# A change to a kernel

A Trainium2 kernel in raw Bass for eight cores. Each change is traced through the code before it is run; then its result is given, and at the end why.

## The inputs

From the reference program:

~~~python
kernel_name = 'mk_prb_d1_jaxref_2048_6486e7'
def setup_inputs(seed: int = 0):
    np.random.seed(seed)
    _w = jnp.asarray
    def _L0_attn_setup():
        import jax, jax.numpy as jnp
        import numpy as np
        D_MODEL = 2048
        NUM_HEADS = 16
        NUM_GROUPS = 4
        HEAD_DIM = D_MODEL // NUM_HEADS
        ROPE_THETA = 10000.0
        def apply_rope(x):
            B, S, H, Dh = x.shape
            inv_freq = 1.0 / ROPE_THETA ** (jnp.arange(0, Dh, 2, dtype=jnp.float32) / Dh)
            pos = jnp.arange(S, dtype=jnp.float32)
            ang = pos[:, None] * inv_freq[None, :]
            cos = jnp.cos(ang)[None, :, None, :]
            sin = jnp.sin(ang)[None, :, None, :]
            x1 = x[..., 0::2]
            x2 = x[..., 1::2]
            r1 = x1 * cos - x2 * sin
            r2 = x1 * sin + x2 * cos
            return jnp.stack([r1, r2], axis=-1).reshape(B, S, H, Dh)
        key = jax.random.key(seed)
        kx, kq, kk, kv, ko = jax.random.split(key, 5)
        B, S = (4, 4096)
        x = jax.random.normal(kx, (B, S, D_MODEL), dtype=jnp.float32)
        init = 0.02
        Wq = jax.random.normal(kq, (D_MODEL, D_MODEL), dtype=jnp.float32) * init
        Wk = jax.random.normal(kk, (D_MODEL, D_MODEL), dtype=jnp.float32) * init
        Wv = jax.random.normal(kv, (D_MODEL, D_MODEL), dtype=jnp.float32) * init
        Wo = jax.random.normal(ko, (D_MODEL, D_MODEL), dtype=jnp.float32) * init
        return {'x': x, 'Wq': Wq, 'Wk': Wk, 'Wv': Wv, 'Wo': Wo}
    _L0_attn_in = _L0_attn_setup()
    def _L0_ffn_setup():
        import jax, jax.numpy as jnp
        import numpy as np
        DIM = 2048
        HID = 5632
        ZERO_POINT = 128.0
        def _qlinear(x, wq, scale):
            W = (wq.astype(jnp.float32) - ZERO_POINT) * scale[:, None]
            return jnp.einsum('bsd,hd->bsh', x, W)
        key = jax.random.key(seed)
        ks = jax.random.split(key, 7)
        B, S = (4, 2048)
        sg = jax.random.uniform(ks[1], (HID,)) * (0.02 / np.sqrt(DIM)) + 0.0001
        su = jax.random.uniform(ks[3], (HID,)) * (0.02 / np.sqrt(DIM)) + 0.0001
        sd = jax.random.uniform(ks[5], (DIM,)) * (0.02 / np.sqrt(HID)) + 0.0001
        return {'x': jax.random.normal(ks[0], (B, S, DIM), dtype=jnp.float32), 'wq_gate': jax.random.randint(ks[2], (HID, DIM), 0, 256, dtype=jnp.int32), 's_gate': sg, 'wq_up': jax.random.randint(ks[4], (HID, DIM), 0, 256, dtype=jnp.int32), 's_up': su, 'wq_down': jax.random.randint(ks[6], (DIM, HID), 0, 256, dtype=jnp.int32), 's_down': sd}
    _L0_ffn_in = _L0_ffn_setup()
    _d = {
        "L0_attn_x": _L0_attn_in["x"],
        "L0_attn_Wq": _L0_attn_in["Wq"],
        "L0_attn_Wk": _L0_attn_in["Wk"],
        "L0_attn_Wv": _L0_attn_in["Wv"],
        "L0_attn_Wo": _L0_attn_in["Wo"],
        "L0_ffn_wq_gate": _L0_ffn_in["wq_gate"],
        "L0_ffn_s_gate": _L0_ffn_in["s_gate"],
        "L0_ffn_wq_up": _L0_ffn_in["wq_up"],
        "L0_ffn_s_up": _L0_ffn_in["s_up"],
        "L0_ffn_wq_down": _L0_ffn_in["wq_down"],
        "L0_ffn_s_down": _L0_ffn_in["s_down"],
    }
    _x0 = _d["L0_attn_x"]
    _d["L0_attn_x"] = jax.random.normal(jax.random.fold_in(jax.random.key(seed), 1), (2, 8192, 2048), dtype=_x0.dtype)
    del _x0
    return _d
~~~

## The kernel

This version passes the check below. Parts that the changes do not touch are left out, as marked.

~~~python
import numpy as np
import contextlib
import ml_dtypes
import concourse.bass as bass
import concourse.mybir as mybir
from concourse.bass_utils import run_bass_kernel_spmd
F32 = mybir.dt.float32
BF16 = mybir.dt.bfloat16
U8 = mybir.dt.uint8
AF = mybir.ActivationFunctionType
ALU = mybir.AluOpType
AX = mybir.AxisListType
D = 2048
HID = 5632
NH = 16
T = 2048
CH = 1024
NCH = 2
NGRP = CH // 8
NBAT = NGRP // 4
PERM = [(h % 4) * 4 + h // 4 for h in range(NH)]
RSQ = 0.08838834764831845
EPS = 1e-5
SHIFT = -8.0
KB = 1024
GP = (7, 7, 8)
GOFF = (0, 7, 14)
EARLY = 4
X1A, X2B, DAB, S1, SA, SB, S2 = range(7)
D1, D7, D2, D5, D6 = range(5)
class Unit:
    def __init__(self, kind, c, u, i, nj):
        self.kind = kind
        self.c = c
        self.u = u
        self.i = i
        self.nj = nj
        self.ct = -1
        self.mat = self.pr = self.g = self.j = self.op = 0
        self.ld = 0
# ... lines 41 to 44 left out
    ct = 0
    def unit(kind, c, nj):
        un = Unit(kind, c, len(units), n[kind], nj)
        n[kind] += 1
        units.append(un)
        queue = (kind in ("qkv", "wo"), un.u % 2)
        loaded[queue] = loaded.get(queue, 0) + 1
        un.ld = loaded[queue]
        return un
# ... lines 54 to 73 left out
def build_program():
    nc = bass.Bass("TRN2", target_bir_lowering=False)
    dx = nc.dram_tensor("x", [T, D], F32, kind="ExternalInput").ap()
    dwq = nc.dram_tensor("wq", [8, 128, 4096], BF16, kind="ExternalInput").ap()
    dwk = nc.dram_tensor("wk", [8, 128, 4096], BF16, kind="ExternalInput").ap()
    dwv = nc.dram_tensor("wv", [8, 128, 4096], BF16, kind="ExternalInput").ap()
    dwo = nc.dram_tensor("wo", [8, 128, 4096], BF16, kind="ExternalInput").ap()
    dwg = nc.dram_tensor("wg", [22, 128, 4096], U8, kind="ExternalInput").ap()
    dwu = nc.dram_tensor("wu", [22, 128, 4096], U8, kind="ExternalInput").ap()
    dwd = nc.dram_tensor("wd", [8, 128, 11264], U8, kind="ExternalInput").ap()
    dsg = nc.dram_tensor("sg", [44, 128], F32, kind="ExternalInput").ap()
    dsu = nc.dram_tensor("su", [44, 128], F32, kind="ExternalInput").ap()
    dsd = nc.dram_tensor("sd", [16, 128], F32, kind="ExternalInput").ap()
    deye = nc.dram_tensor("eye", [128, 128], F32, kind="ExternalInput").ap()
    dmskt = nc.dram_tensor("mskt", [128, 512], BF16, kind="ExternalInput").ap()
    dy = nc.dram_tensor("y", [T, D], F32, kind="ExternalOutput").ap()
    scr = nc.dram_tensor("scr", [NCH, 8, 128, 2048], F32).ap()
    xnd = nc.dram_tensor("xnd", [CH, D], BF16).ap()
    BASE = 17408
    names = {}
    def at(name, shape, dt, o):
        k = names[name] = names.get(name, 0) + 1
        return nc.alloc_sbuf_tensor_at(f"{name}_{k}", shape, dt, offset=BASE + int(o))
    X7 = at("X7", [128, 7 * 4096], BF16, 0)
    R1, R2, R3 = 56 * KB, 88 * KB, 120 * KB
    Kb = at("Kb", [128, 16384], BF16, R1)
    AT = [at("att", [128, 512], BF16, R1 + 28 * KB + 1024 * k) for k in range(4)]
    YT = [at("yt", [128, 1024], BF16, R1 + 28 * KB + 2048 * k) for k in range(2)]
    xbuf = [at("xbuf", [128, 2048], F32, R1 + 8 * KB * k) for k in range(4)]
    Qb = at("Qb", [128, 16384], BF16, R2)
    xn_b = [at("xn_b", [128, 2048], BF16, R2 + 4 * KB * k) for k in range(4)]
    TX = [at("TX", [128, 8192], BF16, o) for o in (R2 + 16 * KB, R3 + 16 * KB)]
    ACTP = [at("actp", [128, 3584], BF16, (R1 if j < 4 else R2) + 7 * KB * (j % 4)) for j in range(8)]
    Vb = at("Vb", [128, 16384], BF16, R3)
    xb1 = [at("xb1", [128, 2048], F32, R3 + 8 * KB * k) for k in range(2)]
    xn1 = [at("xn1", [128, 2048], BF16, R3 + 16 * KB + 4 * KB * k) for k in range(2)]
    asum = at("asum", [128, 12288], BF16, R3)
    ASUM = {SB: 0, SA: 4096, DAB: 8192}
    ST = [at("st", [128, 2048], F32, R3 + 8 * KB * k) for k in range(2)]
    STW = [at("stw", [128, 2048], F32, o) for o in (R3 + 24 * KB, 194 * KB)]
    RAW = [at("raw", [128, 4096], BF16, (152 + 8 * k) * KB) for k in range(2)]
    DF = [at("wdf", [128, 5120], BF16, (168 + 10 * k) * KB) for k in range(2)]
    SNAP = [at("snap", [128, 512], F32, (188 + 2 * k) * KB) for k in range(3)]
    EB = [at("e_b", [128, 512], BF16, 194 * KB + 1024 * k) for k in range(4)]
    G = at("gate", [128, 2048], BF16, 194 * KB)
    TMP = at("acttmp", [128, 1024], BF16, 198 * KB)
    VT = [at("vt", [128, 576], BF16, 200 * KB + 1152 * k) for k in range(3)]
    OT = [at("outT", [128, 2048], BF16, (194 + 4 * k) * KB) for k in range(2)]
    m = 200 * KB + 3 * 1152
    def ata(name, shape, dt, nbytes):
        nonlocal m
        m = (m + 63) // 64 * 64
        t = at(name, shape, dt, m)
        m += nbytes
        return t
# ... lines 129 to 133 left out
    suT = ata("suT", [128, 44], F32, 192)
# ... lines 135 to 145 left out
    p0 = nc.alloc_psum_tensor("p0", [128, 512], F32)
    p1 = nc.alloc_psum_tensor("p1", [128, 512], F32)
    p2 = nc.alloc_psum_tensor("p2", [128, 512], F32)
    p3 = nc.alloc_psum_tensor("p3", [128, 512], F32)
    ps = nc.alloc_psum_tensor("ps", [128, 2048], F32)
    BA, BB, BC, BF = p0[:], p1[:], p2[:], p3[:]
    def sideb(k):
        return ps[:].bitcast(BF16)[:, k * 1024:(k + 1) * 1024]
    stx = contextlib.ExitStack()
    def sem(name):
        return stx.enter_context(nc.semaphore(name))
# ... lines 157 to 162 left out
    s_xt = sem("s_xt")
    s_raw = [sem(f"s_raw{k}") for k in range(2)]
    s_r8 = [sem(f"s_r8{k}") for k in range(2)]
    s_do = [sem(f"s_do{k}") for k in range(2)]
    s_acc = [sem(f"s_acc{k}") for k in range(2)]
    s_scr = [sem(f"s_scr{k}") for k in range(2)]
    s_vt = [sem(f"s_vt{k}") for k in range(3)]
    s_at = [sem(f"s_at{k}") for k in range(4)]
# ... lines 171 to 185 left out
    p_prod = sem("p_prod")
    v_df = sem("v_df")
    a_ct = sem("a_ct")
    a_sn = sem("a_sn")
    v_c = sem("v_c")
    a_qe = sem("a_qe")
    a_we = sem("a_we")
    a_g = sem("a_g")
    v_a = sem("v_a")
    v_as = sem("v_as")
# ... lines 196 to 206 left out
    v_at = sem("v_at")
    DST = [Qb, Kb, Vb]
    DW = [dwq, dwk, dwv]
    UNITS = schedule()
    PER = len(UNITS) // NCH
    QKV = 24
    EF0 = QKV
    WO0 = QKV + 2 * EARLY
    FZ0 = PER - 8
    TILES = (0, 4, 1, 5, 2, 6, 3, 7)
    SC_AT = (2, 4, 6, 7)
    AV_AT = {4: (1, 3, 5, 6), 5: (1, 3, 5, 6, 7)}
    AV_N = (4, 5, 4, 5, 4, 5, 5)
    AV_0 = (0, 4, 9, 13, 18, 22, 27)
    def batch(n):
        return n // 2 + 16 * (n % 2)
    def scores_of(un, m):
        if un.kind == "qkv" and un.mat == 2 and m in SC_AT:
            return 4 * un.pr + SC_AT.index(m)
        return None
    def av_of(un, m):
        k = un.u - un.c * PER - EF0
        if 0 <= k < len(AV_N) and m in AV_AT[AV_N[k]]:
            return AV_0[k] + AV_AT[AV_N[k]].index(m)
        return None
    def view(t, off, dims):
        row = t[:].ap[0][0]
        return bass.AP(t, off, [[row, 128]] + dims)
    def operand(un, name, j):
        if un.kind in ("qkv", "gate", "up"):
            return X7[:, (name * 8 + j) * 512:(name * 8 + j + 1) * 512]
        if un.kind == "wo":
            if name in ASUM:
                return asum[:, ASUM[name] + j * 512:ASUM[name] + (j + 1) * 512]
            return quarter(name)[:, j]
        return act(name, j)
    def quarter(name):
        o = {X1A: 0, S2: 64, S1: 8192, X2B: 8192 + 64}[name]
        return view(Qb, o, [[8, 8], [128, 64], [1, 8]])
    def act(name, j):
        return ACTP[j][:, name * 512:(name + 1) * 512]
    def block(un, k, j):
        o = (k * un.nj + j) * 128
        return RAW[un.u % 2][:, o:o + 128]
    def diff(un, k, j):
        o = (k * un.nj + j) * 128
        return DF[un.u % 2][:, o:o + 128]
    def qkv_dst(un, b, tb):
        ob = 2 * un.pr + b
        slot = PERM[ob] if un.mat == 0 else ob
        return DST[un.mat][:].rearrange("p (g s i) -> p g s i", s=NH, i=8)[:, tb * 64:(tb + 1) * 64, slot, :]
    def by8(ap):
        return ap.rearrange("p (g i) -> p g i", i=8)
    def issue_x(e, k, half):
        if k >= 4:
            e.wait_ge(a_xn, 2 * (k - 3))
        rows = TILES[k] * 128 + 64 * half
        e.dma_start(xbuf[k % 4][64 * half:64 * half + 64, :], dx[rows:rows + 64, :]).then_inc(s_x[k % 4], 16)
    def sync_program(e):
        def load_raw(un):
            u = un.u
            if u >= 2:
                e.wait_ge(v_df, 2 * (u - 2) + 2)
                e.wait_ge(p_prod, 7 * (u - 2) + 2)
            src = DW[un.mat][un.pr] if un.kind == "qkv" else dwo[un.op]
            e.dma_start(RAW[u % 2][:], src).then_inc(s_raw[u % 2], 16)
        def turn_v(c, n):
            t = NBAT * c + n
            if n >= 3:
                e.wait_ge(p_av, t - 2)
            else:
                e.wait_ge(v_one, c + 1)
            b = batch(n)
            e.dma_start_transpose(view(VT[n % 3], 0, [[144, 4], [1, 128]]),
                                  Vb[:, b * 512:(b + 1) * 512]).then_inc(s_vt[n % 3], 16)
        def turn_a(c, n):
            e.wait_ge(a_at, NBAT * c + n + 1)
            b = batch(n)
            e.dma_start_transpose(view(Qb, b * 512, [[128, 4], [1, 128]]), AT[n % 4][:]).then_inc(s_at[n % 4], 16)
        def store_partial(un):
            k = un.op % 2
            e.wait_ge(a_we, 2 * un.i + 2)
            e.wait_ge(v_c, 5 * un.u + 5)
            e.dma_start(scr[un.c, un.op], STW[k][:]).then_inc(s_do[k], 16)
        def load_last(un):
            k = un.op % 2
            e.wait_ge(s_acc[0], 16 * 8 * (un.c + 1))
            e.wait_ge(s_acc[1], 16 * 8 * (un.c + 1))
            if un.op >= 2:
                e.wait_ge(v_f, 4 * (un.i - 1))
            e.dma_start(ST[k][:], scr[un.c, un.op]).then_inc(s_scr[k], 16)
        def turn_rows():
            e.wait_ge(p_prod, 7 * FZ0)
            e.wait_ge(s_xn[0], 16 * 4)
            e.wait_ge(s_xn[1], 16 * 4)
            e.wait_ge(s_do[0], 16 * 4)
            for t, o, r, q in ((X7, X1A * 4096, 0, 0), (TX[1], 0, 512, 0), (X7, X2B * 4096, 512, 1024),
                               (TX[1], 4096, 0, 1024)):
                e.dma_start_transpose(view(t, o, [[512, 8], [1, 512]]), xnd[r:r + 512, q:q + 1024]).then_inc(s_xt, 16)
        for c in range(NCH):
# ... lines 307 to 319 left out
            for n in range(3):
                turn_v(c, n)
            for n in range(NBAT):
                if n == 28:
                    load_raw(UNITS[base + WO0])
                turn_a(c, n)
                if n + 3 < NBAT:
                    turn_v(c, n + 3)
            load_raw(UNITS[base + WO0 + 1])
            for k in range(8):
                if k + 2 < 8:
                    load_raw(UNITS[base + WO0 + k + 2])
# ... lines 332 to 342 left out
    def gpsimd_program(e):
# ... lines 344 to 348 left out
        def load_row(i):
            if i >= 2:
                e.wait_ge(a_xn, 2 * (8 + i - 1))
            rows = CH + 128 * i
            e.dma_start(xb1[i % 2][:], dx[rows:rows + 128, :]).then_inc(s_x1[i % 2], 16)
        def store_row(i):
            e.wait_ge(a_xn, 2 * (8 + i + 1))
            e.dma_start(xnd[128 * i:128 * i + 128, :], xn1[i % 2][:]).then_inc(s_xn[i % 2], 16)
        def copy_rows(k):
            e.dma_start(dy[128 * k:128 * k + 128, :], dx[128 * k:128 * k + 128, :]).then_inc(s_yx, 16)
        def load_raw(un):
            u = un.u
            e.wait_ge(v_df, 2 * (u - 2) + 2)
            e.wait_ge(p_prod, 7 * (u - 2) + 2)
            if un.kind == "gate":
                src = dwg[GOFF[un.g] + un.j]
            elif un.kind == "up":
                src = dwu[GOFF[un.g] + un.j]
            else:
                src = dwd[un.op][:, GOFF[un.g] * 512:(GOFF[un.g] + un.nj) * 512]
            e.dma_start(RAW[u % 2][:, 0:un.nj * 512], src).then_inc(s_r8[u % 2], 16)
        def add_partial(un):
            k = un.op % 2
            e.wait_ge(a_f, 4 * un.i + 4)
            if un.op == 0 and un.g == 0:
                e.wait_ge(s_do[0], 16 * 4 * (un.c + 1))
                e.wait_ge(s_do[1], 16 * 4 * (un.c + 1))
            if un.op == 0 and un.g == 1:
                e.wait_ge(s_acc[0], 16 * (8 * un.c + 4))
                e.wait_ge(s_acc[1], 16 * (8 * un.c + 4))
            e.dma_start(scr[un.c, un.op], ST[k][:], accum_op=ALU.add).then_inc(s_acc[k], 16)
        def add_out(un):
            if un.c == 0 and un.op == 0:
                e.wait_ge(s_yx, 16 * 16)
            for h in range(2):
                e.wait_ge(a_yt, 2 * un.i + h + 1)
                rows = dy[un.c * CH + h * 512:un.c * CH + (h + 1) * 512, :].rearrange("(j p) cc -> p j cc", p=128)
                e.dma_start(rows[:, :, un.op * 256:(un.op + 1) * 256],
                            YT[h][:].rearrange("p (j cc) -> p j cc", j=4), accum_op=ALU.add).then_inc(s_y[h], 16)
        for c in range(NCH):
            base = c * PER
            if c == 0:
                e.wait_ge(a_xn, 2 * 8)
                load_row(0)
                load_row(1)
                for i in range(8):
                    store_row(i)
                    copy_rows(2 * i)
                    copy_rows(2 * i + 1)
                    if i + 2 < 8:
                        load_row(i + 2)
            for k in range(EF0, PER):
# ... lines 401 to 403 left out
                    load_raw(UNITS[base + k + 1])
                if k + 2 < PER and UNITS[base + k + 2].ct >= 0:
                    load_raw(UNITS[base + k + 2])
                if un.kind == "fa":
                    add_partial(un)
                if un.kind == "fz" and un.op > 0:
                    add_out(UNITS[base + k - 1])
            add_out(UNITS[base + PER - 1])
    def tensor_program(e):
        def wait_b(w):
            if w.kind == "qkv":
                e.wait_ge(a_qe, 2 * w.i + 1)
            elif w.kind == "wo":
                e.wait_ge(a_we, 2 * w.i + 1)
            elif w.kind == "gate":
                e.wait_ge(a_g, 4 * w.i + 1)
            elif w.kind == "up":
                e.wait_ge(v_a, 4 * w.i + 1)
            elif w.kind == "fa":
                e.wait_ge(a_f, 4 * w.i + 1)
            else:
                e.wait_ge(v_f, 4 * w.i + 1)
        def wait_c(w):
            if w.kind == "qkv":
                e.wait_ge(a_qe, 2 * w.i + 2)
            elif w.kind == "wo":
                e.wait_ge(a_we, 2 * w.i + 2)
            elif w.kind == "gate":
                e.wait_ge(a_g, 4 * w.i + 2)
            elif w.kind == "up":
                e.wait_ge(v_a, 4 * w.i + 2)
            elif w.kind == "fa":
                e.wait_ge(a_f, 4 * w.i + 2)
            else:
                e.wait_ge(v_f, 4 * w.i + 2)
        def product(un, bank, weights, k, name, first):
            for j in range(un.nj):
                ins = e.matmul(bank, weights(un, k, j), operand(un, name, j),
                               start=(first and j == 0), stop=(j == un.nj - 1), skip_group_check=True)
            ins.then_inc(p_prod, 1)
        def scores(c, n):
            t = NBAT * c + n
            b = batch(n)
            if n == 0:
                last = UNITS[c * PER + 15]
                e.wait_ge(a_qe, 2 * last.i + 2)
                e.wait_ge(v_c, 5 * last.u + 5)
            if n >= 4:
                e.wait_ge(a_exp, t - 3)
            bank = ps[:, (n % 4) * 512:(n % 4 + 1) * 512]
            for j in range(4):
                g = b * 4 + j
                ins = e.matmul(bank[:, j * 128:(j + 1) * 128], Kb[:, g * 128:(g + 1) * 128],
                               Qb[:, g * 128:(g + 1) * 128], start=True, stop=True, skip_group_check=True)
            ins.then_inc(p_sc, 1)
# ... lines 459 to 473 left out
        def beside(un, m):
            n = scores_of(un, m)
            if n is not None:
                scores(un.c, n)
            n = av_of(un, m)
            if n is not None:
                with_v(un.c, n)
        def unit(un):
# ... lines 482 to 488 left out
                else:
                    e.wait_ge(s_xt, 16 * 4)
                e.wait_ge(v_xs, 12 * (un.c + 1))
            if un.kind == "wo" and un.op == 0:
                e.wait_ge(v_at, 10 * (un.c + 1))
            if un.kind in ("fa", "fz") and un.op == 0:
                e.wait_ge(v_as, 3 * (22 * un.c + GOFF[un.g] + GP[un.g]))
            if w is not None:
                wait_b(w)
            if un.ct >= 0:
                e.wait_ge(a_ct, un.ct + 1)
            else:
                e.wait_ge(s_raw[u % 2], 16 * un.ld)
            product(un, BB, block, 0, SB, True)
            beside(un, 1)
            if w is not None:
                wait_c(w)
            product(un, BC, block, 3, SA, True)
            beside(un, 2)
            if w is not None:
                e.wait_ge(v_c, 5 * w.u + 4)
            e.wait_ge(v_df, 2 * u + 1)
            product(un, BA, diff, D1, DAB, True)
            beside(un, 3)
            e.wait_ge(a_sn, 3 * u + 1)
            e.wait_ge(v_df, 2 * u + 2)
            product(un, BB, diff, D5, X2B, False)
            beside(un, 4)
            if un.kind == "fz" and un.op > 0:
                transposes(UNITS[u - 1])
            e.wait_ge(a_sn, 3 * u + 2)
            product(un, BC, diff, D2, X1A, False)
            beside(un, 5)
            e.wait_ge(a_sn, 3 * u + 3)
            product(un, BA, diff, D7, S2, False)
            beside(un, 6)
            product(un, BF, diff, D6, S1, False)
            beside(un, 7)
        def transposes(un):
            ot = OT[un.op % 2]
            e.wait_ge(v_f, 4 * un.i + 4)
            for h, tiles in ((0, (2, 1)), (1, (0, 3))):
                if un.op >= 2:
                    e.wait_ge(a_yt, 2 * (un.i - 2) + h + 1)
                bank = sideb(2 * (un.op % 2) + h)
                for j in range(4):
                    for b in range(2):
                        o = tiles[b] * 512 + j * 128
                        ins = e.transpose(bank[:, j * 256 + b * 128:j * 256 + (b + 1) * 128], ot[:, o:o + 128], eye_b[:])
                ins.then_inc(p_tp, 1)
# ... lines 539 to 562 left out
        for un in UNITS:
# ... lines 564 to 566 left out
    def vector_program(e):
# ... lines 568 to 580 left out
        def mask(c, n):
            t = NBAT * c + n
            b = batch(n)
            if t == 0:
                e.wait_ge(s_msk, 16)
            e.wait_ge(a_exp, t + 1)
            e.tensor_tensor(Qb[:, b * 512:(b + 1) * 512], EB[n % 4][:], mkt[:], ALU.min).then_inc(v_pm, 1)
        def inverse(c, n):
            t = NBAT * c + n
            e.wait_ge(p_av, t + 1)
            if n >= 3:
                e.wait_ge(a_at, t - 2)
            e.reciprocal(ri4[:, (n % 3) * 4:(n % 3) * 4 + 4],
                         view(ps, (n % 2) * 1024 + 128, [[256, 4]])).then_inc(v_ri, 1)
        def attn_sums(c, q):
            def part(name):
                o = {X1A: 0, S2: 64, S1: 8192, X2B: 8192 + 64}[name] + 32 * q * 128
                return view(Qb, o, [[8, 8], [128, 32], [1, 8]])
            def dst(name):
                return view(asum, ASUM[name] + 256 * q, [[512, 8], [8, 32], [1, 8]])
            for k in range(4):
                e.wait_ge(s_at[k], 16 * (8 * c + 4 * (q + 1)))
            if q == 0:
                for k in range(3):
                    e.wait_ge(s_vt[k], 16 * (c + 1) * len(range(k, NBAT, 3)))
            else:
                e.wait_ge(p_av, NBAT * (c + 1))
            e.tensor_tensor(dst(SB), part(S1), part(X2B), ALU.add).then_inc(v_at, 1)
            e.tensor_tensor(dst(SA), part(X1A), part(S2), ALU.add).then_inc(v_at, 1)
            e.tensor_tensor(dst(DAB), part(X1A), part(X2B), ALU.subtract).then_inc(v_at, 1)
            n = 10 * c + 5 * q
            e.wait_ge(v_at, n + 2)
            e.tensor_tensor(part(S2), part(S2), part(X2B), ALU.add).then_inc(v_at, 1)
            e.tensor_tensor(part(S1), part(S1), part(X1A), ALU.add).then_inc(v_at, 1)
        def stats(n, buf):
            sl = n % 4
            for j in range(4):
                ins = e.bn_stats(bn6[:, 24 * sl + 6 * j:24 * sl + 6 * j + 6], buf[:, 512 * j:512 * (j + 1)])
            ins.then_inc(v_bn, 1)
            e.wait_ge(v_bn, n + 1)
            e.bn_aggr(mv2[:, 2 * sl:2 * sl + 2], bn6[:, 24 * sl:24 * sl + 24]).then_inc(v_agg, 1)
        def scale_of(n):
            sl = n % 4
            e.wait_ge(a_std, n + 1)
            e.reciprocal(rstd[:, sl:sl + 1], stdt[:, sl:sl + 1]).then_inc(v_rc, 1)
            e.wait_ge(v_rc, n + 1)
            e.tensor_scalar(nmr[:, sl:sl + 1], mv2[:, 2 * sl:2 * sl + 1], rstd[:, sl:sl + 1], -1.0,
                            ALU.mult, ALU.mult).then_inc(v_nmr, 1)
        def sums(c, q):
            col = q * 128
            tx = view(TX[c], col, [[4096, 2], [512, 8], [1, 128]])
            e.tensor_tensor(view(X7, S1 * 4096 + col, [[4096, 2], [512, 8], [1, 128]]), tx,
                            view(X7, X1A * 4096 + col, [[0, 2], [512, 8], [1, 128]]), ALU.add).then_inc(v_xs, 1)
            e.tensor_tensor(view(X7, SB * 4096 + col, [[4096, 2], [512, 8], [1, 128]]), tx,
                            view(X7, X2B * 4096 + col, [[0, 2], [512, 8], [1, 128]]), ALU.add).then_inc(v_xs, 1)
            e.tensor_tensor(view(X7, DAB * 4096 + col, [[512, 8], [1, 128]]),
                            view(X7, X1A * 4096 + col, [[512, 8], [1, 128]]),
                            view(X7, X2B * 4096 + col, [[512, 8], [1, 128]]), ALU.subtract).then_inc(v_xs, 1)
# ... lines 639 to 649 left out
        def beside(un, m):
            n = scores_of(un, m)
            if n is not None:
                mask(un.c, n)
            n = av_of(un, m)
            if n is not None:
                inverse(un.c, n)
        def unit(un):
# ... lines 658 to 709 left out
            if un.kind == "fz":
                e.scalar_tensor_tensor(ot[:, 512:1024], BC, sdT[:, o1:o1 + 1], st[:, 512:1024],
                                       ALU.mult, ALU.add).then_inc(v_f, 1)
            if un.kind == "wo":
                if un.op >= 2:
                    e.wait_ge(s_do[un.op % 2], 16 * (i // 2))
            beside(un, 5)
            e.wait_ge(p_prod, 7 * u + 6)
            e.wait_ge(v_c, 5 * u + 2)
            if un.kind == "qkv":
                e.tensor_tensor(qkv_dst(un, 0, 0), by8(s3[:]), by8(BA), ALU.add).then_inc(v_c, 1)
            elif un.kind == "wo":
                e.tensor_tensor(STW[un.op % 2][:, 1024:1536], s3[:], BA, ALU.add).then_inc(v_c, 1)
            else:
                e.tensor_tensor(s3[:], s3[:], BA, ALU.add).then_inc(v_c, 1)
            if un.kind == "up":
                e.wait_ge(v_c, 5 * u + 4)
                e.scalar_tensor_tensor(act(X1A, un.j), s3[:], suT[:, h0:h0 + 1], G[:, 1024:1536],
                                       ALU.mult, ALU.mult).then_inc(v_a, 1)
            if un.kind == "fz":
                e.wait_ge(v_c, 5 * u + 4)
                e.scalar_tensor_tensor(ot[:, 1024:1536], s3[:], sdT[:, o0:o0 + 1], st[:, 1024:1536],
                                       ALU.mult, ALU.add).then_inc(v_f, 1)
            beside(un, 6)
            e.wait_ge(p_prod, 7 * u + 7)
            e.wait_ge(v_c, 5 * u + 3)
            if un.kind == "qkv":
                e.tensor_tensor(qkv_dst(un, 1, 1), by8(s1[:]), by8(BF), ALU.add).then_inc(v_c, 1)
            elif un.kind == "wo":
                e.tensor_tensor(STW[un.op % 2][:, 1536:2048], s1[:], BF, ALU.add).then_inc(v_c, 1)
            else:
                e.tensor_tensor(s1[:], s1[:], BF, ALU.add).then_inc(v_c, 1)
            if un.kind == "up":
                e.wait_ge(v_c, 5 * u + 5)
                e.scalar_tensor_tensor(act(X2B, un.j), s1[:], suT[:, h1:h1 + 1], G[:, 1536:2048],
                                       ALU.mult, ALU.mult).then_inc(v_a, 1)
                e.wait_ge(v_a, 4 * i + 4)
                a = ACTP[un.j]
                tmp = view(TMP, 0, [[512, 2], [1, 512]])
                e.tensor_tensor(view(a, S1 * 512, [[512, 2], [1, 512]]), tmp,
                                view(a, X1A * 512, [[0, 2], [1, 512]]), ALU.add).then_inc(v_as, 1)
                e.tensor_tensor(view(a, SB * 512, [[512, 2], [1, 512]]), tmp,
                                view(a, X2B * 512, [[0, 2], [1, 512]]), ALU.add).then_inc(v_as, 1)
                e.tensor_tensor(act(DAB, un.j), act(X1A, un.j), act(X2B, un.j), ALU.subtract).then_inc(v_as, 1)
            if un.kind == "fz":
                e.wait_ge(v_c, 5 * u + 5)
                e.scalar_tensor_tensor(ot[:, 1536:2048], s1[:], sdT[:, o1:o1 + 1], st[:, 1536:2048],
                                       ALU.mult, ALU.add).then_inc(v_f, 1)
            beside(un, 7)
            if k == EF0 + 6:
                attn_sums(un.c, 0)
            if k == EF0 + 7:
                attn_sums(un.c, 1)
            if un.kind == "fz" and un.c == 0 and 3 <= un.op <= 6:
                if un.op == 3:
# ... lines 765 to 771 left out
        def evict_xnt(i):
            pb = sideb((2 * i + 1) % 4)
            e.wait_ge(p_tr, 2 * i + 2)
            col = TILES[i] % 4 * 128
            if TILES[i] < 4:
                dst = view(TX[0], 4096 + col, [[512, 8], [1, 128]])
            else:
                dst = view(X7, X2B * 4096 + col, [[512, 8], [1, 128]])
            e.tensor_copy(dst, pb.rearrange("p (k t) -> p k t", t=128)).then_inc(v_xnt, 1)
# ... lines 781 to 796 left out
        for un in UNITS:
# ... lines 798 to 804 left out
    def scalar_program(e):
        def center(un):
            u, n = un.u, un.nj * 128
            e.wait_ge(v_df, 2 * u + 2)
            blocks = view(RAW[u % 2], 0, [[3 * n, 2], [1, n]])
            e.activation(blocks, blocks, AF.Identity, bias=zp_t[:]).then_inc(a_ct, 1)
# ... lines 811 to 821 left out
        def exponential(c, n):
            t = NBAT * c + n
            e.wait_ge(p_sc, t + 1)
            if n >= 4:
                e.wait_ge(v_pm, t - 3)
            e.activation(EB[n % 4][:], ps[:, (n % 4) * 512:(n % 4 + 1) * 512], AF.Exp, bias=shift_t[:],
                         scale=RSQ).then_inc(a_exp, 1)
# ... lines 829 to 838 left out
        def beside(un, m):
            n = scores_of(un, m)
            if n is not None:
                exponential(un.c, n)
            n = av_of(un, m)
            if n is not None:
                scaled(un.c, n)
        def out_tiles(un):
            for h in range(2):
                e.wait_ge(p_tp, 2 * un.i + h + 1)
                if un.i > 0:
                    e.wait_ge(s_y[h], 16 * un.i)
                e.activation(YT[h][:], sideb(2 * (un.op % 2) + h), AF.Copy).then_inc(a_yt, 1)
        def unit(un):
# ... lines 853 to 860 left out
            beside(un, 1)
            e.wait_ge(p_prod, 7 * u + 2)
            if w is not None:
                e.wait_ge(v_c, 5 * w.u + 3)
            e.activation(s4[:], BC, AF.Copy).then_inc(a_sn, 1)
            beside(un, 2)
            if u + 1 < len(UNITS) and UNITS[u + 1].ct >= 0:
                center(UNITS[u + 1])
            e.wait_ge(p_prod, 7 * u + 3)
            if w is not None:
                e.wait_ge(v_c, 5 * w.u + 5)
            e.activation(BF, BA, AF.Copy).then_inc(a_sn, 1)
            beside(un, 3)
            if un.c == 0 and k < 16:
                normalize(un)
            if un.kind == "fz" and un.op > 0:
                out_tiles(UNITS[u - 1])
# ... lines 878 to 890 left out
                beside(un, 6)
                beside(un, 7)
            if un.kind == "wo":
                st = STW[un.op % 2]
                if un.op >= 2:
                    e.wait_ge(s_do[un.op % 2], 16 * (i // 2))
                elif un.op == 0:
                    e.wait_ge(v_at, 10 * (un.c + 1))
                e.wait_ge(v_c, 5 * u + 2)
                e.activation(st[:, 0:512], BB, AF.Copy).then_inc(a_we, 1)
                e.wait_ge(v_c, 5 * u + 3)
                e.activation(st[:, 512:1024], BC, AF.Copy).then_inc(a_we, 1)
            if un.kind == "gate":
                h0, h1 = 2 * (GOFF[un.g] + un.j), 2 * (GOFF[un.g] + un.j) + 1
                if i > 0:
                    e.wait_ge(v_a, 4 * i)
                if un.g == 0 and un.j == EARLY:
                    e.wait_ge(s_do[1], 16 * 4 * (un.c + 1))
                e.wait_ge(v_c, 5 * u + 2)
                e.activation(G[:, 0:512], BB, AF.Silu, scale=sgT[:, h0:h0 + 1]).then_inc(a_g, 1)
                beside(un, 4)
                e.wait_ge(v_c, 5 * u + 3)
# ... lines 913 to 940 left out
        def root(n):
            sl = n % 4
            e.wait_ge(v_agg, n + 1)
            e.activation(stdt[:, sl:sl + 1], mv2[:, 2 * sl + 1:2 * sl + 2], AF.Sqrt, bias=eps_t[:]).then_inc(a_std, 1)
        def normalize(un):
            k = un.u
            t, sl = k // 2, (8 + k // 2) % 4
            if k % 2 == 0:
                root(8 + t)
            else:
                e.wait_ge(v_nmr, 8 + t + 1)
                if t >= 2:
                    e.wait_ge(s_xn[t % 2], 16 * (t // 2))
                for h in range(2):
                    e.activation(xn1[t % 2][:, h * 1024:(h + 1) * 1024], xb1[t % 2][:, h * 1024:(h + 1) * 1024],
                                 AF.Identity, bias=nmr[:, sl:sl + 1], scale=rstd[:, sl:sl + 1]).then_inc(a_xn, 1)
        for i in range(4):
            issue_x(e, i, 1)
        for k, (dst, w, bank) in enumerate(((sgT, 44, BA), (suT, 44, BB), (sdT, 16, BC))):
# ... lines 960 to 962 left out
        def evict_xnt(i):
            e.wait_ge(p_tr, 2 * i + 1)
            col = TILES[i] % 4 * 128
            if TILES[i] < 4:
                dst = view(X7, X1A * 4096 + col, [[512, 8], [1, 128]])
            else:
                dst = view(TX[0], col, [[512, 8], [1, 128]])
            e.activation(dst, sideb((2 * i) % 4).rearrange("p (k t) -> p k t", t=128), AF.Copy).then_inc(a_xnt, 1)
# ... lines 971 to 984 left out
        for un in UNITS:
# ... lines 986 to 996 left out
_NC_CACHE = {}
def _prep_weights(Wq, Wk, Wv, Wo, wq_gate, wq_up, wq_down):
    def proj_tile(W):
        t = np.ascontiguousarray(W.T).reshape(16, 128, 8, 2, 128).transpose(2, 1, 3, 0, 4).reshape(8, 128, 4096)
        t = np.ascontiguousarray(t)
        return np.ascontiguousarray(
            t.view(np.uint8).reshape(8, 128, 4096, 4)[..., 2:4]).view(ml_dtypes.bfloat16).reshape(8, 128, 4096)
    def low_byte(a):
        a = np.ascontiguousarray(a)
        return np.ascontiguousarray(a.view(np.uint8).reshape(*a.shape, 4)[..., 0])
    def gu_tile(W):
        return low_byte(np.ascontiguousarray(W.T).reshape(16, 128, 22, 2, 128).transpose(2, 1, 3, 0, 4).reshape(22, 128, 4096))
# ... lines 1009 to 1012 left out
def kernel(L0_attn_x, L0_attn_Wq, L0_attn_Wk, L0_attn_Wv, L0_attn_Wo,
# ... lines 1014 to 1016 left out
    wq, wk, wv, wo, wg, wu, wd = _prep_weights(
        np.asarray(L0_attn_Wq, np.float32), np.asarray(L0_attn_Wk, np.float32),
        np.asarray(L0_attn_Wv, np.float32), np.asarray(L0_attn_Wo, np.float32),
        np.asarray(L0_ffn_wq_gate, np.int32), np.asarray(L0_ffn_wq_up, np.int32),
        np.asarray(L0_ffn_wq_down, np.int32))
# ... lines 1022 to 1026 left out
    mskt = np.tile(np.where(idx[:, None] % 8 == idx[None, :] % 8, 3e38, 0.0), (1, 4)).astype(ml_dtypes.bfloat16)
# ... lines 1028 to 1039 left out
~~~

## The check

Each version is built for the chip and then run in the instruction-level simulator with its race detector on. The run must end, and the outputs must be finite and agree with the reference within bounds. A version can fail by a data race, a semaphore race, a deadlock, NaN or inf, wrong values, a read of memory that it has not written, or a refusal by the build. The simulator fills memory that was never written with NaN and refuses most reads of bytes that still belong to an earlier tile.

## Change 1, to the kernel above

~~~diff
--- before.py
+++ after.py
@@ -25,7 +25,7 @@
 KB = 1024
 GP = (7, 7, 8)
 GOFF = (0, 7, 14)
-EARLY = 4
+EARLY = 5
 X1A, X2B, DAB, S1, SA, SB, S2 = range(7)
 D1, D7, D2, D5, D6 = range(5)
 class Unit:
@@ -104,13 +104,14 @@
     xn_b = [at("xn_b", [128, 2048], BF16, R2 + 4 * KB * k) for k in range(4)]
     TX = [at("TX", [128, 8192], BF16, o) for o in (R2 + 16 * KB, R3 + 16 * KB)]
     ACTP = [at("actp", [128, 3584], BF16, (R1 if j < 4 else R2) + 7 * KB * (j % 4)) for j in range(8)]
+    ACT4 = at("actp", [128, 3584], BF16, 144 * KB)
     Vb = at("Vb", [128, 16384], BF16, R3)
     xb1 = [at("xb1", [128, 2048], F32, R3 + 8 * KB * k) for k in range(2)]
     xn1 = [at("xn1", [128, 2048], BF16, R3 + 16 * KB + 4 * KB * k) for k in range(2)]
     asum = at("asum", [128, 12288], BF16, R3)
     ASUM = {SB: 0, SA: 4096, DAB: 8192}
     ST = [at("st", [128, 2048], F32, R3 + 8 * KB * k) for k in range(2)]
-    STW = [at("stw", [128, 2048], F32, o) for o in (R3 + 24 * KB, 194 * KB)]
+    STW = [at("stw", [128, 512], F32, o) for o in (R1 + 28 * KB, 194 * KB, 196 * KB, R1 + 30 * KB, 198 * KB, 200 * KB)]
     RAW = [at("raw", [128, 4096], BF16, (152 + 8 * k) * KB) for k in range(2)]
     DF = [at("wdf", [128, 5120], BF16, (168 + 10 * k) * KB) for k in range(2)]
     SNAP = [at("snap", [128, 512], F32, (188 + 2 * k) * KB) for k in range(3)]
@@ -163,7 +164,7 @@
     s_xt = sem("s_xt")
     s_raw = [sem(f"s_raw{k}") for k in range(2)]
     s_r8 = [sem(f"s_r8{k}") for k in range(2)]
-    s_do = [sem(f"s_do{k}") for k in range(2)]
+    s_do = [sem(f"s_do{k}") for k in range(6)]
     s_acc = [sem(f"s_acc{k}") for k in range(2)]
     s_scr = [sem(f"s_scr{k}") for k in range(2)]
     s_vt = [sem(f"s_vt{k}") for k in range(3)]
@@ -215,9 +216,12 @@
     FZ0 = PER - 8
     TILES = (0, 4, 1, 5, 2, 6, 3, 7)
     SC_AT = (2, 4, 6, 7)
-    AV_AT = {4: (1, 3, 5, 6), 5: (1, 3, 5, 6, 7)}
-    AV_N = (4, 5, 4, 5, 4, 5, 5)
-    AV_0 = (0, 4, 9, 13, 18, 22, 27)
+    AV_AT = {1: (6,), 3: (1, 3, 5), 4: (1, 3, 5, 6)}
+    AV_N = (1, 4, 4, 4, 4, 4, 4, 4, 3)
+    AV_0 = (0, 1, 5, 9, 13, 17, 21, 25, 29)
+    def staged(un, q):
+        n = 32 * un.c + 4 * un.op + q
+        return n % 6, n // 6
     def batch(n):
         return n // 2 + 16 * (n % 2)
     def scores_of(un, m):
@@ -239,12 +243,14 @@
             if name in ASUM:
                 return asum[:, ASUM[name] + j * 512:ASUM[name] + (j + 1) * 512]
             return quarter(name)[:, j]
-        return act(name, j)
+        return act(un, name, j)
     def quarter(name):
         o = {X1A: 0, S2: 64, S1: 8192, X2B: 8192 + 64}[name]
         return view(Qb, o, [[8, 8], [128, 64], [1, 8]])
-    def act(name, j):
-        return ACTP[j][:, name * 512:(name + 1) * 512]
+    def pair(un, j):
+        return ACT4 if un.g == 0 and j == 4 else ACTP[j]
+    def act(un, name, j):
+        return pair(un, j)[:, name * 512:(name + 1) * 512]
     def block(un, k, j):
         o = (k * un.nj + j) * 128
         return RAW[un.u % 2][:, o:o + 128]
@@ -284,10 +290,13 @@
             b = batch(n)
             e.dma_start_transpose(view(Qb, b * 512, [[128, 4], [1, 128]]), AT[n % 4][:]).then_inc(s_at[n % 4], 16)
         def store_partial(un):
-            k = un.op % 2
-            e.wait_ge(a_we, 2 * un.i + 2)
-            e.wait_ge(v_c, 5 * un.u + 5)
-            e.dma_start(scr[un.c, un.op], STW[k][:]).then_inc(s_do[k], 16)
+            for q in range(4):
+                if q < 2:
+                    e.wait_ge(a_we, 2 * un.i + q + 1)
+                else:
+                    e.wait_ge(v_c, 5 * un.u + q + 2)
+                k, n = staged(un, q)
+                e.dma_start(scr[un.c, un.op][:, q * 512:(q + 1) * 512], STW[k][:]).then_inc(s_do[k], 16)
         def load_last(un):
             k = un.op % 2
             e.wait_ge(s_acc[0], 16 * 8 * (un.c + 1))
@@ -299,7 +308,6 @@
             e.wait_ge(p_prod, 7 * FZ0)
             e.wait_ge(s_xn[0], 16 * 4)
             e.wait_ge(s_xn[1], 16 * 4)
-            e.wait_ge(s_do[0], 16 * 4)
             for t, o, r, q in ((X7, X1A * 4096, 0, 0), (TX[1], 0, 512, 0), (X7, X2B * 4096, 512, 1024),
                                (TX[1], 4096, 0, 1024)):
                 e.dma_start_transpose(view(t, o, [[512, 8], [1, 512]]), xnd[r:r + 512, q:q + 1024]).then_inc(s_xt, 16)
@@ -320,11 +328,11 @@
             for n in range(3):
                 turn_v(c, n)
             for n in range(NBAT):
-                if n == 28:
+                if n == 30:
                     load_raw(UNITS[base + WO0])
-                turn_a(c, n)
                 if n + 3 < NBAT:
                     turn_v(c, n + 3)
+                turn_a(c, n)
             load_raw(UNITS[base + WO0 + 1])
             for k in range(8):
                 if k + 2 < 8:
@@ -371,8 +379,8 @@
             k = un.op % 2
             e.wait_ge(a_f, 4 * un.i + 4)
             if un.op == 0 and un.g == 0:
-                e.wait_ge(s_do[0], 16 * 4 * (un.c + 1))
-                e.wait_ge(s_do[1], 16 * 4 * (un.c + 1))
+                for p in range(6):
+                    e.wait_ge(s_do[p], 16 * len(range(p, 32 * (un.c + 1), 6)))
             if un.op == 0 and un.g == 1:
                 e.wait_ge(s_acc[0], 16 * (8 * un.c + 4))
                 e.wait_ge(s_acc[1], 16 * (8 * un.c + 4))
@@ -385,6 +393,7 @@
                 rows = dy[un.c * CH + h * 512:un.c * CH + (h + 1) * 512, :].rearrange("(j p) cc -> p j cc", p=128)
                 e.dma_start(rows[:, :, un.op * 256:(un.op + 1) * 256],
                             YT[h][:].rearrange("p (j cc) -> p j cc", j=4), accum_op=ALU.add).then_inc(s_y[h], 16)
+        copied = 0
         for c in range(NCH):
             base = c * PER
             if c == 0:
@@ -393,8 +402,6 @@
                 load_row(1)
                 for i in range(8):
                     store_row(i)
-                    copy_rows(2 * i)
-                    copy_rows(2 * i + 1)
                     if i + 2 < 8:
                         load_row(i + 2)
             for k in range(EF0, PER):
@@ -404,6 +411,9 @@
                     load_raw(UNITS[base + k + 1])
                 if k + 2 < PER and UNITS[base + k + 2].ct >= 0:
                     load_raw(UNITS[base + k + 2])
+                if un.c == 0 and un.kind in ("gate", "up") and un.i >= EARLY and copied < 16:
+                    copy_rows(copied)
+                    copied += 1
                 if un.kind == "fa":
                     add_partial(un)
                 if un.kind == "fz" and un.op > 0:
@@ -441,6 +451,25 @@
                 ins = e.matmul(bank, weights(un, k, j), operand(un, name, j),
                                start=(first and j == 0), stop=(j == un.nj - 1), skip_group_check=True)
             ins.then_inc(p_prod, 1)
+        def last_pair_last(un, w):
+            three = ((BB, block, 0, SB), (BC, block, 3, SA), (BA, diff, D1, DAB))
+            for bank, weights, k, name in three:
+                if name == SB:
+                    wait_b(w)
+                    e.wait_ge(a_ct, un.ct + 1)
+                elif name == SA:
+                    wait_c(w)
+                else:
+                    e.wait_ge(v_c, 5 * w.u + 4)
+                    e.wait_ge(v_df, 2 * un.u + 1)
+                for j in range(un.nj - 1):
+                    e.matmul(bank, weights(un, k, j), operand(un, name, j), start=(j == 0), stop=False,
+                             skip_group_check=True)
+            e.wait_ge(v_as, 3 * (22 * un.c + GOFF[un.g] + GP[un.g]))
+            for bank, weights, k, name in three:
+                j = un.nj - 1
+                e.matmul(bank, weights(un, k, j), operand(un, name, j), start=False, stop=True,
+                         skip_group_check=True).then_inc(p_prod, 1)
         def scores(c, n):
             t = NBAT * c + n
             b = batch(n)
@@ -489,36 +518,43 @@
                 else:
                     e.wait_ge(s_xt, 16 * 4)
                 e.wait_ge(v_xs, 12 * (un.c + 1))
-            if un.kind == "wo" and un.op == 0:
-                e.wait_ge(v_at, 10 * (un.c + 1))
+            first = un.kind == "wo" and un.op == 0
+            if first:
+                e.wait_ge(v_at, 10 * un.c + 6)
             if un.kind in ("fa", "fz") and un.op == 0:
-                e.wait_ge(v_as, 3 * (22 * un.c + GOFF[un.g] + GP[un.g]))
-            if w is not None:
-                wait_b(w)
-            if un.ct >= 0:
-                e.wait_ge(a_ct, un.ct + 1)
-            else:
-                e.wait_ge(s_raw[u % 2], 16 * un.ld)
-            product(un, BB, block, 0, SB, True)
-            beside(un, 1)
-            if w is not None:
-                wait_c(w)
-            product(un, BC, block, 3, SA, True)
-            beside(un, 2)
-            if w is not None:
-                e.wait_ge(v_c, 5 * w.u + 4)
-            e.wait_ge(v_df, 2 * u + 1)
-            product(un, BA, diff, D1, DAB, True)
-            beside(un, 3)
+                e.wait_ge(v_as, 3 * (22 * un.c + GOFF[un.g] + GP[un.g] - 1))
+                last_pair_last(un, w)
+            else:
+                if w is not None:
+                    wait_b(w)
+                if un.ct >= 0:
+                    e.wait_ge(a_ct, un.ct + 1)
+                else:
+                    e.wait_ge(s_raw[u % 2], 16 * un.ld)
+                product(un, BB, block, 0, SB, True)
+                beside(un, 1)
+                if w is not None:
+                    wait_c(w)
+                if first:
+                    e.wait_ge(v_at, 10 * un.c + 7)
+                product(un, BC, block, 3, SA, True)
+                beside(un, 2)
+                if first:
+                    e.wait_ge(v_at, 10 * un.c + 10)
+                if w is not None:
+                    e.wait_ge(v_c, 5 * w.u + 4)
+                e.wait_ge(v_df, 2 * u + 1)
+                product(un, BA, diff, D1, DAB, True)
+                beside(un, 3)
             e.wait_ge(a_sn, 3 * u + 1)
             e.wait_ge(v_df, 2 * u + 2)
             product(un, BB, diff, D5, X2B, False)
             beside(un, 4)
-            if un.kind == "fz" and un.op > 0:
-                transposes(UNITS[u - 1])
             e.wait_ge(a_sn, 3 * u + 2)
             product(un, BC, diff, D2, X1A, False)
             beside(un, 5)
+            if un.kind == "fz" and un.op > 0:
+                transposes(UNITS[u - 1])
             e.wait_ge(a_sn, 3 * u + 3)
             product(un, BA, diff, D7, S2, False)
             beside(un, 6)
@@ -710,21 +746,21 @@
             if un.kind == "fz":
                 e.scalar_tensor_tensor(ot[:, 512:1024], BC, sdT[:, o1:o1 + 1], st[:, 512:1024],
                                        ALU.mult, ALU.add).then_inc(v_f, 1)
-            if un.kind == "wo":
-                if un.op >= 2:
-                    e.wait_ge(s_do[un.op % 2], 16 * (i // 2))
             beside(un, 5)
             e.wait_ge(p_prod, 7 * u + 6)
             e.wait_ge(v_c, 5 * u + 2)
             if un.kind == "qkv":
                 e.tensor_tensor(qkv_dst(un, 0, 0), by8(s3[:]), by8(BA), ALU.add).then_inc(v_c, 1)
             elif un.kind == "wo":
-                e.tensor_tensor(STW[un.op % 2][:, 1024:1536], s3[:], BA, ALU.add).then_inc(v_c, 1)
+                p, n = staged(un, 2)
+                if n > 0:
+                    e.wait_ge(s_do[p], 16 * n)
+                e.tensor_tensor(STW[p][:], s3[:], BA, ALU.add).then_inc(v_c, 1)
             else:
                 e.tensor_tensor(s3[:], s3[:], BA, ALU.add).then_inc(v_c, 1)
             if un.kind == "up":
                 e.wait_ge(v_c, 5 * u + 4)
-                e.scalar_tensor_tensor(act(X1A, un.j), s3[:], suT[:, h0:h0 + 1], G[:, 1024:1536],
+                e.scalar_tensor_tensor(act(un, X1A, un.j), s3[:], suT[:, h0:h0 + 1], G[:, 1024:1536],
                                        ALU.mult, ALU.mult).then_inc(v_a, 1)
             if un.kind == "fz":
                 e.wait_ge(v_c, 5 * u + 4)
@@ -736,29 +772,32 @@
             if un.kind == "qkv":
                 e.tensor_tensor(qkv_dst(un, 1, 1), by8(s1[:]), by8(BF), ALU.add).then_inc(v_c, 1)
             elif un.kind == "wo":
-                e.tensor_tensor(STW[un.op % 2][:, 1536:2048], s1[:], BF, ALU.add).then_inc(v_c, 1)
+                p, n = staged(un, 3)
+                if n > 0:
+                    e.wait_ge(s_do[p], 16 * n)
+                e.tensor_tensor(STW[p][:], s1[:], BF, ALU.add).then_inc(v_c, 1)
             else:
                 e.tensor_tensor(s1[:], s1[:], BF, ALU.add).then_inc(v_c, 1)
             if un.kind == "up":
                 e.wait_ge(v_c, 5 * u + 5)
-                e.scalar_tensor_tensor(act(X2B, un.j), s1[:], suT[:, h1:h1 + 1], G[:, 1536:2048],
+                e.scalar_tensor_tensor(act(un, X2B, un.j), s1[:], suT[:, h1:h1 + 1], G[:, 1536:2048],
                                        ALU.mult, ALU.mult).then_inc(v_a, 1)
                 e.wait_ge(v_a, 4 * i + 4)
-                a = ACTP[un.j]
+                a = pair(un, un.j)
                 tmp = view(TMP, 0, [[512, 2], [1, 512]])
                 e.tensor_tensor(view(a, S1 * 512, [[512, 2], [1, 512]]), tmp,
                                 view(a, X1A * 512, [[0, 2], [1, 512]]), ALU.add).then_inc(v_as, 1)
                 e.tensor_tensor(view(a, SB * 512, [[512, 2], [1, 512]]), tmp,
                                 view(a, X2B * 512, [[0, 2], [1, 512]]), ALU.add).then_inc(v_as, 1)
-                e.tensor_tensor(act(DAB, un.j), act(X1A, un.j), act(X2B, un.j), ALU.subtract).then_inc(v_as, 1)
+                e.tensor_tensor(act(un, DAB, un.j), act(un, X1A, un.j), act(un, X2B, un.j), ALU.subtract).then_inc(v_as, 1)
             if un.kind == "fz":
                 e.wait_ge(v_c, 5 * u + 5)
                 e.scalar_tensor_tensor(ot[:, 1536:2048], s1[:], sdT[:, o1:o1 + 1], st[:, 1536:2048],
                                        ALU.mult, ALU.add).then_inc(v_f, 1)
             beside(un, 7)
-            if k == EF0 + 6:
+            if k == EF0 + 5:
                 attn_sums(un.c, 0)
-            if k == EF0 + 7:
+            if k == EF0 + 8:
                 attn_sums(un.c, 1)
             if un.kind == "fz" and un.c == 0 and 3 <= un.op <= 6:
                 if un.op == 3:
@@ -864,13 +903,13 @@
                 e.wait_ge(v_c, 5 * w.u + 3)
             e.activation(s4[:], BC, AF.Copy).then_inc(a_sn, 1)
             beside(un, 2)
-            if u + 1 < len(UNITS) and UNITS[u + 1].ct >= 0:
-                center(UNITS[u + 1])
             e.wait_ge(p_prod, 7 * u + 3)
             if w is not None:
                 e.wait_ge(v_c, 5 * w.u + 5)
             e.activation(BF, BA, AF.Copy).then_inc(a_sn, 1)
             beside(un, 3)
+            if u + 1 < len(UNITS) and UNITS[u + 1].ct >= 0:
+                center(UNITS[u + 1])
             if un.c == 0 and k < 16:
                 normalize(un)
             if un.kind == "fz" and un.op > 0:
@@ -891,21 +930,26 @@
                 beside(un, 6)
                 beside(un, 7)
             if un.kind == "wo":
-                st = STW[un.op % 2]
-                if un.op >= 2:
-                    e.wait_ge(s_do[un.op % 2], 16 * (i // 2))
-                elif un.op == 0:
-                    e.wait_ge(v_at, 10 * (un.c + 1))
+                if un.op == 0:
+                    for p in range(4):
+                        e.wait_ge(s_at[p], 16 * 8 * (un.c + 1))
+                p, n = staged(un, 0)
+                if n > 0:
+                    e.wait_ge(s_do[p], 16 * n)
                 e.wait_ge(v_c, 5 * u + 2)
-                e.activation(st[:, 0:512], BB, AF.Copy).then_inc(a_we, 1)
+                e.activation(STW[p][:], BB, AF.Copy).then_inc(a_we, 1)
+                p, n = staged(un, 1)
+                if n > 0:
+                    e.wait_ge(s_do[p], 16 * n)
                 e.wait_ge(v_c, 5 * u + 3)
-                e.activation(st[:, 512:1024], BC, AF.Copy).then_inc(a_we, 1)
+                e.activation(STW[p][:], BC, AF.Copy).then_inc(a_we, 1)
             if un.kind == "gate":
                 h0, h1 = 2 * (GOFF[un.g] + un.j), 2 * (GOFF[un.g] + un.j) + 1
                 if i > 0:
                     e.wait_ge(v_a, 4 * i)
                 if un.g == 0 and un.j == EARLY:
-                    e.wait_ge(s_do[1], 16 * 4 * (un.c + 1))
+                    for p in (1, 2, 4, 5):
+                        e.wait_ge(s_do[p], 16 * len(range(p, 32 * (un.c + 1), 6)))
                 e.wait_ge(v_c, 5 * u + 2)
                 e.activation(G[:, 0:512], BB, AF.Silu, scale=sgT[:, h0:h0 + 1]).then_inc(a_g, 1)
                 beside(un, 4)
~~~

### Trace

1. Hunks in order.
   - `EARLY` goes 4 to 5, so `WO0 = QKV + 2 * EARLY` goes 32 to 34 and five gate/up pairs precede wo.
   - `ACT4` is added at 144 KB, 7 KB long, inside R3.
   - `STW` becomes six 2 KB slots at R1+28, 194, 196, R1+30, 198 and 200 KB, and `s_do` becomes six semaphores.
   - `AV_AT`, `AV_N` and `AV_0` spread attention-times-V over nine units; `staged` is added.
   - `act` takes `un`, and `pair` picks `ACT4` for g 0, j 4.
   - `store_partial` sends quarters; `turn_rows` loses a wait on `s_do[0]`.
   - On sync, `turn_v` moves ahead of `turn_a`, and the raw load moves to n 30.
   - `add_partial` waits on six semaphores; `copy_rows` moves into the gate/up units.
   - On the tensor engine: `last_pair_last`, split `v_at` waits, later `transposes`.
   - On the vector engine: wo staging, `pair`, `attn_sums` moved to `EF0 + 5` and `EF0 + 8`.
   - On the scalar engine: `center` later, staged wo copies, and a new wait list for gate j 5.

2. `ACT4` spans 144 to 151 KB. `Vb` is 120 to 152, `asum` 120 to 144, `TX[1]` 136 to 152, `ST` 120 to 136. Does it overwrite `Vb` before the V transposes have read it? It is written in up j 4, two units per early pair putting that at `EF0 + 9`, after `attn_sums(un.c, 0)` on the same engine, which waits for all `s_vt`. `turn_rows` writes `TX[1]` after `p_prod, 7 * FZ0`, hence after every fa product that read `ACT4`. No overlap in time here.

3. `STW` slots. For c 0: op 0 uses slots 0, 1, 2, 3; op 1 uses 4, 5, 0, 1; op 2 uses 2, 3, 4, 5; op 7 (n 28 to 31) uses 4, 5, 0, 1.
   - Slots 0 and 3 lie on `AT` (R1+28 to 32 KB). The scalar engine waits all four `s_at` at `16 * 8 * (un.c + 1)`, and the vector engine has the same count from `attn_sums(c, 1)`.
   - Reuse waits `s_do[p], 16 * n`, so each semaphore has one store in flight, which is what the Trainium skill's DMA page asks for: one semaphore per in-flight slot.
   - Slots 1 and 2 lie on `G`; gate j 5 waits `s_do` for 1, 2, 4 and 5 before writing it.
   - Slots 0 and 3 also lie on `YT`. The chain is `s_do` all, `add_partial`, `s_acc`, `load_last`, `s_scr`, fz, `v_f`, `p_tp`, `out_tiles`. The vector wait on `s_scr` is in left-out lines of `unit`. Nothing printed contradicts the staging.

4. AV tables. 1 + 4·7 + 3 = 32, and `AV_0` holds the running sums 0, 1, 5, 9, 13, 17, 21, 25, 29. The places used (1, 3, 5, 6) are among those the passing tables used. The tables are complete: `EF0` runs n 0 at m 6; `EF0 + 1` runs 1 to 4; `EF0 + 5` runs 17 to 20; `EF0 + 6` runs 21 to 24; `EF0 + 7` runs 25 to 28; `EF0 + 8` runs 29 to 31.

5. Sync order. For n 0: `turn_v(c, 3)` waits `p_av` ≥ 1, then `turn_a(c, 0)` waits `a_at` ≥ 1. For n 27: `turn_v(c, 30)` waits `p_av, t - 2`, that is 28. For n 28: `turn_v(c, 31)` waits 29. Does the swap alone stall? Average n+1 finishing on the tensor engine is a precondition of `a_at` n+1 anyway, so the swap adds no cycle.

6. The moved sums. The vector engine now runs `attn_sums(un.c, 0)` at the end of `EF0 + 5`. Its body is unaltered. It first waits `s_at[k], 16 * (8 * c + 4)`: transposes of n 0 to 15. By the end of `EF0 + 5` the engine has issued `inverse` for n 0 to 20, so these can arrive.

7. Then, for q 0, `e.wait_ge(s_vt[k], 16 * (c + 1) * len(range(k, NBAT, 3)))`. For c 0 the counts are 11, 11 and 10, so it needs n 30, n 31 and n 29: every V transpose of the chunk. Can those be issued while the vector engine stands here? `turn_v(0, 29)` needs `p_av` ≥ 27, `turn_v(0, 30)` needs 28, `turn_v(0, 31)` needs 29. The tensor engine must therefore have done n 0 to 28, and n 28 lies at `EF0 + 7`, m 6.

8. How far can the tensor engine run with the vector engine held?
   - After `EF0 + 5` it has done 21. In `EF0 + 6` it has at most n 21 to 24, so `p_av` ≤ 25, even if `with_v` (left out in part) waited for nothing.
   - n 25 comes at `EF0 + 7` after the first product, behind `wait_b(w)`. For a preceding gate that is `a_g, 4 * w.i + 1`, which the scalar engine raises only after `e.wait_ge(v_c, 5 * u + 2)` for `EF0 + 6`. Those `v_c` increments are in the vector engine's `unit` for `EF0 + 6`, behind the held `attn_sums`.
   - The unit kinds come from partly left-out `schedule`, but `wait_b` for up (`v_a`) also needs the vector engine, and the diff products wait on `v_df`, also raised there.
   - 25 is short of 27, so not even `turn_v(0, 29)` is issued.

9. Is there another source for those increments? `s_vt` is raised only by `turn_v`, on sync, whose only release for n ≥ 3 is `p_av`. Does the unit index differ from the one in `av_of`? The removed `k == EF0 + 6` was exactly the last of the seven old AV units, whose `inverse` at m 7 precedes the sums, so `k` is the unit's place in the chunk. There, all 32 inverses had been issued before the wait. At `EF0 + 5` eleven are still to come. The circle is vector waiting for `s_vt`, sync waiting for `p_av`, tensor waiting for a count that hangs on vector's `v_c`.

10. The rest.
    - `attn_sums(c, 1)` at `EF0 + 8` waits `p_av` 32 and `s_at` 8 each, after the last inverse at m 5.
    - The split `v_at` waits follow the order of increments: 6 is SB of q 1, 7 is SA, 10 is all.
    - `last_pair_last` uses three banks, each started once at j 0 and stopped at the last j. By the PSUM page of the Trainium skill a `first_mm` clears its own bank only, so the three open groups are apart.
    - `copy_rows` all come before the `add_out` wait on `s_yx` of 256, given 16 calls over the later gate/up units.
    - None of these comes before `EF0 + 5` of chunk 0.

11. Forecast. The circle of steps 7 to 9 is met in the first chunk on every schedule: the wait for all V transposes was moved ahead of the work that lets the last ones be issued. Of the printed changes reached earlier (AV tables, sync order, `center`) none shows a race. A hang is expected, with vector, sync and tensor waiting on one another.

Verdict before the run: it deadlocks (chance of passing: 3 in 100).

### Result

The version deadlocked.

~~~text
DeadlockException: Deadlock detected!
simulate(): machine quiescent with 5 timeline(s) still parked — deadlock:
  Core 0: DVE waits for SP, SP waits for ACT, ACT waits for DVE.
  Core 0: DVE is stuck at I-16277 (EventSemaphore, just before kernel.py:644): s_vt0 (Sem126) is 144 and must be >= 176. SP I-307 (DmaTransposeAnt, kernel.py:286) would add 16, but comes 11 instructions after I-296, where SP is stuck; 12 more instructions would add to it.
  Core 0: SP is stuck at I-296 (EventSemaphore, just before kernel.py:291): a_at (Sem169) is 21 and must be >= 22. ACT I-20987 (Activation, kernel.py:875) would add 1, but comes 5 instructions after I-20982, where ACT is stuck; 42 more instructions would add to it.
  Core 0: ACT is stuck at I-20982 (EventSemaphore, just before kernel.py:875): v_ri (Sem168) is 21 and must be >= 22. DVE I-16292 (Reciprocal, kernel.py:629) would add 1, but comes 15 instructions after I-16277, where DVE is stuck; 42 more instructions would add to it.
  Core 0: PL is stuck at I-846 (EventSemaphore, just before kernel.py:377): v_df (Sem150) is 62 and must be >= 64. DVE I-16288 (TensorTensor, kernel.py:613) would add 1, but comes 11 instructions after I-16277, where DVE is stuck; 337 more instructions would add to it.
  Core 0: PE is stuck at I-3840 (EventSemaphore, just before kernel.py:451): a_sn (Sem152) is 91 and must be >= 92. ACT I-20990 (Activation, kernel.py:904) would add 1, but comes 8 instructions after I-20982, where ACT is stuck; 508 more instructions would add to it.
~~~

## Trying a fix

Steps 7 to 9 found it: DVE needs `s_vt0` 176 but has 144, while SP needs `a_at` 22 and ACT needs `v_ri` 22, raised by a later DVE `inverse`. The repair must put q 0 after n 28; `EF0 + 7` is the earliest such unit.

~~~diff
--- before.py
+++ after.py
@@ -796,5 +796,5 @@
                                        ALU.mult, ALU.add).then_inc(v_f, 1)
             beside(un, 7)
-            if k == EF0 + 5:
+            if k == EF0 + 7:
                 attn_sums(un.c, 0)
             if k == EF0 + 8:
~~~

By the end of `EF0 + 7`, `inverse` has been issued for n 0 to 28, so `p_av` can reach 29 and `turn_v(c, 31)` can go out after `turn_a(c, 27)`. The full `s_vt` wait stays, protecting `Vb` beneath `asum`, and ACT4 is still written later. The hang hid wo staging, `last_pair_last` and the later `transposes`; their printed counts agree, but left-out lines leave some risk of a race there. Chance of passing: 86 in 100.

The patched version passed the check.

The pass confirms that q 0 may run at the end of `EF0 + 7`; the patched version was not run on a chip. This cures the ring; the call now comes two units later than in change 1, and one unit later than in the first kernel. "The repair must put q 0 after n 28" is too strict for DVE: the printed waits before `turn_v(c, 31)` need `p_av` 29 and `a_at` 28, so inverse 27 suffices there. No run tested the other hunks alone.

## Why change 1 failed

The rule comes from the code and the message: an in-order engine may not wait for counts that its own later instructions release. In the first kernel the call came at `EF0 + 6`, after all 32 inverses had been issued, so the same wait could be met.

The count guards real bytes: q 0 of `asum`, spread in runs of 256 over elements 0 to 12031, lies in batches 0 to 23 of `Vb`, and batch 15 is n 30. A chip would hang as well.

The trace in hindsight. Steps 6 to 8 decided it, but the ring was drawn wrongly.

Step 9, "whose only release for n ≥ 3 is `p_av`": false. SP is in order and `turn_a` stands between; it was stuck with `a_at` at 21, needing 22.

Step 9, "tensor waiting for a count that hangs on vector's `v_c`": false. PE waited for `a_sn` 92 with 91, from ACT, itself parked on `v_ri`. Step 11's "vector, sync and tensor" should name ACT in place of tensor.

Step 8's bound `p_av` ≤ 25 holds; PE had likely done 23, since 92 = 3·30 + 2 lies after m 3 of `EF0 + 6`.

`schedule` was partly unseen, and `with_v` wholly, not "in part" as step 8 says: only its call is printed. The patched version's pass leaves steps 2 to 5 and 10 uncontradicted in the simulator.

To carry over. When a block with waits is moved earlier on an in-order engine, list for each count the last producer it needs, and check that this producer does not depend on that engine's own later instructions. If the count guards a buffer's reuse, check which bytes are really written before judging a smaller count.
